# A change to a kernel

A Trainium2 kernel in Tile. Each change is traced through the code before it is run; then its result is given, and at the end why.

## The inputs

From the reference program:

~~~python
kernel_name = 'mk_gnn_resnorm_d1_gnn_r8_608c05'
~~~

The reference program's inputs, by name, type and shape:

~~~text
x: float32 [6250, 256]
src: int32 [200000]
dst: int32 [200000]
L0_gnn_W_gc: float32 [256, 256]
L0_gnn_b_gc: float32 [256]
L0_gnn_W_res: float32 [256, 256]
L0_gnn_b_res: float32 [256]
L0_gnn_Wg: float32 [256, 64]
L0_gnn_bg: float32 [64]
L0_gnn_w1: float32 [64, 256, 512]
L0_gnn_b1: float32 [64, 512]
L0_gnn_w2: float32 [64, 512, 256]
L0_gnn_b2: float32 [64, 256]
L0_gnn_gamma: float32 [256]
L0_gnn_beta: float32 [256]
~~~

## The kernel

This version passes the check below. Parts that the changes do not touch are left out, as marked.

~~~python
from contextlib import ExitStack
import concourse.bass as bass
import concourse.tile as tile
from concourse import mybir
from concourse.bass import ds
from concourse.masks import make_identity
from concourse._compat import with_exitstack
F32 = mybir.dt.float32
F32R = mybir.dt.float32r
BF16 = mybir.dt.bfloat16
FP16 = mybir.dt.float16
I32 = mybir.dt.int32
# ... lines 13 to 16 left out
PSUM = bass.MemoryType.PSUM
DRAM = bass.MemoryType.DRAM
DVE_E = mybir.EngineType.DVE
SP_E = mybir.EngineType.SP
PE_E = mybir.EngineType.PE
ACT_E = mybir.EngineType.Activation
N = 6250
TP = 125
NT = N // TP
D = 256
# ... lines 27 to 34 left out
WIN = 128
# ... lines 36 to 44 left out
SIZES = ((2, 416), (5, 384), (7, 320), (12, 288), (22, 256), (31, 224), (40, 192), (46, 160), (64, 128))
FIRST = max(s for r, s in SIZES)
MOST = -(-FIRST // 128)
HAVE = [max(r for r, s in SIZES if s > 128 * k) for k in range(1, MOST)]
ENDS = [r + sum(min(r, h) for h in HAVE) for r in HAVE]
COLS = E + sum(HAVE)
# ... lines 51 to 55 left out
def _place(r):
    return r + sum(min(r, h) for h in HAVE), 1 + sum(r < h for h in HAVE), next(s for a, s in SIZES if r < a)
# ... lines 58 to 60 left out
def _plan():
# ... lines 62 to 72 left out
    while 16.0 + 1.03 * (pe + (NGU - g) * 0.265) < (NGU - g) * 1.77:
# ... lines 74 to 88 left out
        dense.append((g, k, w, n))
# ... lines 90 to 92 left out
    while g < NGU:
# ... lines 94 to 96 left out
        gather.append((g, k))
# ... lines 98 to 112 left out
def gnn_moe_kernel(ctx, tc, x_in, src, dst, bases, nexts, firsts, parts, lasts, W_gc, b_gc, W_res, b_res, Wg, bg, w1, b1, w2, b2,
                   gamma, beta, out):
    nc = tc.nc
    V, S, G, T = nc.vector, nc.scalar, nc.gpsimd, nc.tensor
    def floor_div(o, v, by):
        V.tensor_scalar(o, v, 1.0 / by, 0.5 / by - 0.5, op0=ALU.mult, op1=ALU.add)
        V.tensor_scalar(o, o, MAGIC, MAGIC, op0=ALU.add, op1=ALU.subtract)
# ... lines 120 to 131 left out
    dram = ctx.enter_context(tc.tile_pool(name="dram", bufs=1, space=DRAM))
# ... lines 133 to 137 left out
    y_dram = dram.tile([2 * N + 128 * COLS, D], F32, name="y_dram")
    const = ctx.enter_context(tc.tile_pool(name="const", bufs=1))
# ... lines 140 to 142 left out
    G.iota(iota_f, pattern=[[1, 128]], base=0, channel_multiplier=0,
           allow_small_or_imprecise_dtypes=True)
# ... lines 145 to 151 left out
    G.iota(pidx, pattern=[[0, 1]], base=0, channel_multiplier=1,
           allow_small_or_imprecise_dtypes=True)
# ... lines 154 to 158 left out
    with tc.tile_pool(name="edges", bufs=1) as ep, ExitStack() as later:
# ... lines 160 to 171 left out
        some = ep.tile([1, 1], I32, name="some")
# ... lines 173 to 185 left out
        with tc.tile_pool(name="late", bufs=1) as lp, tc.tile_pool(name="both", bufs=2) as bp, \
                tc.tile_pool(name="deg", bufs=1) as dp, tc.tile_pool(name="hot", bufs=2) as hp, \
                tc.tile_pool(name="ld", bufs=2) as ld, \
                tc.tile_pool(name="ps_deg", bufs=1, space=PSUM) as ps_deg, \
                tc.tile_pool(name="ps_a", bufs=2, space=PSUM) as ps_a:
# ... lines 191 to 219 left out
            for k, w in enumerate((W_gc, W_res)):
# ... lines 221 to 228 left out
            for c, (g0, k, w, n) in enumerate(DENSE):
                if c == ND - 1 or DENSE[c + 1][2] != w:
                    G.memset(wide[:, DENSE[a][0]:g0 + k * n], float(w - 1))
                    wides.append((DENSE[a][0], g0 + k * n, w))
# ... lines 233 to 244 left out
            for k, values in enumerate((LOW, HIGH)):
                c = 0
                while c < NC:
                    m = 1
                    while c + m < NC and values[c + m] == values[c]:
                        m += 1
                    G.memset(limits[:, k, c:c + m], float(values[c]))
# ... lines 252 to 309 left out
            def placed():
# ... lines 311 to 314 left out
                T.transpose(pp, clip, ident)
# ... lines 316 to 319 left out
            def turned(t):
                pt = ps_a.tile([128, 2, TP], F32, name="pt")
                for k in range(2):
                    T.transpose(pt[:, k, :], state[t - t % 2][:, t % 2, k * 128:(k + 1) * 128], ident[:TP, :TP])
# ... lines 324 to 326 left out
            def project(t):
                pr = ps_a.tile([TP, 2 * D], F32, name="pr")
                for k in range(2):
                    T.matmul(pr, state["fT", t][:, k, :], wcat[:, k, :], start=(k == 0), stop=(k == 1))
# ... lines 331 to 351 left out
            off = [(S.activation, (keyg[:, g0 - GD:g0 - GD + k], dstf[:, g0:g0 + k], AF.Identity),
                    neg[:, ND + c:ND + c + 1]) for c, (g0, k) in enumerate(GATHER)]
            YR = 2 * N // 128
            def zero_rows(r, n):
                nc.sync.dma_start(out=y_dram[0:128 * YR, :].rearrange("(p r) d -> p r d", p=128)[:, r:r + n, :],
                                  in_=zeros[:, None, :D].to_broadcast([128, n, D]))
            turned(0)
            for i in range(NGR // CG):
# ... lines 360 to 384 left out
                for c in range(CG):
                    r = c % 2
                    T.matmul(degp[64 * r:64 * r + 64, :], hot_row[:, c // 2, :, r],
# ... lines 388 to 392 left out
                if i == 48:
                    zero_rows(YR - 1, 1)
                    nc.sync.dma_start(out=y_dram[128 * YR:2 * N, :], in_=zeros[:2 * N - 128 * YR, :D])
# ... lines 396 to 413 left out
            for k in range(2):
                T.matmul(pd, fold[:, k, :], dsb[:, k::2], start=(k == 0), stop=(k == 1))
# ... lines 416 to 431 left out
            T.transpose(pdm, dmax.to_broadcast([TP, 128]), ident[:TP, :TP])
# ... lines 433 to 436 left out
        def add_to_nodes(res, idx):
            G.indirect_dma_start(out=z_dram[:, :], out_offset=bass.IndirectOffsetOnAxis(ap=idx, axis=0),
                                 in_=res, in_offset=None, compute_op=ALU.add)
        with tc.tile_pool(name="xs", bufs=1) as xs, tc.tile_pool(name="hotg", bufs=2) as hg, \
                tc.tile_pool(name="res", bufs=1) as rsp, tc.tile_pool(name="rows", bufs=1) as rp, \
                tc.tile_pool(name="hotc", bufs=2) as hc, tc.tile_pool(name="cnt", bufs=1) as cp, \
                tc.tile_pool(name="ps_c", bufs=4, space=PSUM) as ps_c, \
                tc.tile_pool(name="ps_s", bufs=1, space=PSUM) as ps_s, \
                tc.tile_pool(name="ps_g", bufs=2, space=PSUM) as ps_g:
            counts = [cp.tile([128, NT, WIN], F32R, name=f"counts{i}") for i in range(2)]
            for i, t0, clear in [(0, t0, c) for t0, c in zip(range(0, NT - 10, 10), (V, G, V, G))] + \
# ... lines 448 to 451 left out
            for i in range(NR):
# ... lines 453 to 455 left out
                ring.append(r)
            def fetch(r, idx):
                G.indirect_dma_start(out=f32(r[:, :2 * D]), out_offset=None, in_=h_dram[:, :],
                                     in_offset=bass.IndirectOffsetOnAxis(ap=idx, axis=0))
            def add_rows(pg, r, hot, first, last):
                T.matmul(pg, hot, r[:, D:], start=first, stop=False)
                T.matmul(pg[:, :D], hot, r[:, :D], start=False, stop=last)
            def rows_of(col, name):
                to = rsp.tile([WIN, WIN], F32, name=name)
                V.tensor_scalar(to, iota_f, shift[:, col:col + 1], None, op0=ALU.is_equal)
                return to
            def sums_done(res, c):
                row = nc.values_load(base_i[0:1, c:c + 1], engines=(SP_E,), min_val=0, max_val=N,
                                     skip_runtime_bounds_check_because="at most N")
# ... lines 470 to 482 left out
            def left_edges():
# ... lines 484 to 487 left out
                T.transpose(pn, nmis[:, 0:1], ident)
# ... lines 489 to 497 left out
            groups = [(c, j, i) for c, (g0, k, w, n) in enumerate(DENSE) for j in range(n) for i in range(k)]
# ... lines 499 to 509 left out
            def count(g):
# ... lines 511 to 516 left out
                T.matmul(pc, los[g // PAIRS][:, r // 2, :, r % 2], hots.pop(g), start=(i == 0),
                         stop=(i == k - 1))
                if i == k - 1:
                    if j % 8 == 0:
                        _, live["at"] = nc.values_load_multi_w_load_instructions(
                            places[c:c + 1, j:j + 8], engines=(ACT_E, DVE_E), min_val=0, max_val=WIN - w,
                            skip_runtime_bounds_check_because="clipped to what the window leaves")
                    carried(1)
                    at, pc = live["at"][j % 8], pc.rearrange("p (t w) -> p t w", w=w)
                    if j == 0:
                        live["adds"], live["carry"], live["puts"] = [], [], []
                    if c == 0 and j == 0:
                        live["puts"].append(S.copy(counts[0][:, :, :w], pc).ins)
                    else:
                        if j == 0:
                            step = nc.values_load(step_i[0:1, c:c + 1], engines=(DVE_E,), min_val=0, max_val=WIN - 1,
                                                  skip_runtime_bounds_check_because="clipped to the window")
                            put = S.copy(counts[c % 2][:, :, 1:w], pc[:, :, 1:])
                            to, had = counts[c % 2][:, :, 0:1], counts[(c - 1) % 2][:, :, ds(step, 1)]
                        else:
                            put = S.copy(counts[c % 2][:, :, 1:][:, :, ds(at, w - 1)], pc[:, :, 1:])
                            to = had = counts[c % 2][:, :, ds(at, 1)]
                        for a in live["adds"]:
                            tc.declare_no_dep(put.ins, a, reason="other columns of the window")
                        live["carry"].append((to, pc[:, :, 0:1], had, j))
                        live["puts"].append(put.ins)
# ... lines 543 to 547 left out
            def carried(but):
                while len(live["carry"]) > but:
                    to, more, had, j = live["carry"].pop(0)
                    add = V.tensor_tensor(to, more, f32(had), ALU.add).ins
                    tc.add_manual_dep(add, live["puts"][j].name, SYNCED, reason="its bank, and the column of the part in front")
                    for a in live["puts"][j + 1:]:
                        tc.declare_no_dep(add, a, reason="columns behind it")
                    live["adds"].append(add)
            def multiply(c, t):
                sm, by = banks[c % 2][:, :D + 2], counts[c % 2][:TP, t, :]
                T.matmul(sm, by, hrow[:, t, D:], start=(t == 0), stop=False)
                T.matmul(sm[:, :D], by, hrow[:, t, :D], start=False, stop=(t == NT - 1))
# ... lines 560 to 565 left out
            def last_rows():
                pw, res = banks[(ND - 1) % 2][:, :D + 2], ends_met["dense"]
                T.matmul(pw, rows_of(ND, "overd"), ends_met["gather"], start=True, stop=True)
# ... lines 569 to 591 left out
            def x_turn(bank, xr, n):
                for u in range(n):
                    for k in range(2):
                        T.transpose(bank[:, (2 * u + k) * TP:(2 * u + k + 1) * TP], xr[:, u, k * 128:(k + 1) * 128],
# ... lines 596 to 599 left out
            def x_logits(bank, xT, n):
                for u in range(n):
                    for k in range(2):
                        T.matmul(bank[:TP, u * E:(u + 1) * E], xT[:, (2 * u + k) * TP:(2 * u + k + 1) * TP],
                                 wgate[:, k, :], start=(k == 0), stop=(k == 1))
            def x_top(bank, n, to, toi):
# ... lines 606 to 617 left out
                def copied():
                    V.tensor_copy(to, best[:, :n, :2])
# ... lines 620 to 654 left out
            def dense():
# ... lines 656 to 659 left out
                made_of = 1
                for q in range(HOTS - 1):
                    hot_of(q)
                    if q % 3 == 2:
                        halves(made_of)
                        made_of += 2
                S.activation(counts[0][:, NT - 10:, :], iota_f[:, None, :].to_broadcast([128, 10, WIN]), AF.Copy, scale=0.0)
                g, n = 0, DENSE[0][1] * DENSE[0][3]
                for g in range(n):
                    yield of_one_hots(0) / n, lambda g=g: count(g)
                    if g % 4 == 3:
                        yield 1.0, lambda t=made_of: halves(t)
                        made_of += 2
                for c in range(ND):
# ... lines 674 to 680 left out
                    for t in range(NT):
                        for g in todo.get(t, []):
                            yield us, lambda g=g: count(g)
                        if c == 0 and t % 2 == 0 and made_of < NT:
                            yield 1.0, lambda t=made_of: halves(t)
                            made_of += 2
                            if made_of > NT:
# ... lines 688 to 694 left out
            rows = [(i, g) for i, (g0, k) in reversed(list(enumerate(GATHER))) for g in range(g0, g0 + k)]
# ... lines 696 to 708 left out
            def gather(n):
# ... lines 710 to 722 left out
                if g == g0 + k - 1:
                    if not top:
                        T.matmul(live["pg"], live["overg"], ends_met["gather"], start=False, stop=True)
# ... lines 726 to 747 left out
            ge = later.enter_context(tc.tile_pool(name="gen", bufs=1))
# ... lines 749 to 751 left out
            with tc.For_i(0, n_groups, 1) as gi:
# ... lines 753 to 768 left out
                for k in range(2):
                    T.transpose(pe[:, k, :], ends[:, k:k + 1].to_broadcast([128, 128]), ident)
# ... lines 771 to 783 left out
                with tc.For_i(0, n_win, 1):
                    at = ge.tile([128, 1], F32, name="at")
                    V.tensor_sub(at, ends[:, 0:1], start)
# ... lines 787 to 791 left out
                    V.tensor_scalar(hot, iota_f, at, None, op0=ALU.is_equal)
# ... lines 793 to 812 left out
    ones = ctx.enter_context(tc.tile_pool(name="onepool", bufs=1)).tile([128, 128], F32, name="ones")
    V.memset(ones, 1.0)
    b1T = ctx.enter_context(tc.tile_pool(name="b1pool", bufs=1)).tile([128, 4, E], F32, name="b1T")
    xpool = ctx.enter_context(tc.tile_pool(name="xpool", bufs=1))
    x = xpool.tile([TP, NT, D], F32, name="x")
    rpool = ctx.enter_context(tc.tile_pool(name="route", bufs=1))
    ids = rpool.tile([128, COLS], I32, name="ids")
    dest = rpool.tile([128, COLS], I32, name="dest")
# ... lines 821 to 832 left out
    rtp = tc.tile_pool(name="rt", bufs=1)
# ... lines 834 to 842 left out
    going = [rt.tile([TP, E, n], BF16, name=f"going{k}") for k, n in enumerate((NA, NB))]
    for g, n in zip(going, (NA, NB)):
# ... lines 845 to 851 left out
    G.iota(dump, pattern=[[128, COLS]], base=2 * N + 1, channel_multiplier=1,
           allow_small_or_imprecise_dtypes=True)
# ... lines 854 to 864 left out
    for k, (r, s) in enumerate(SIZES):
# ... lines 866 to 869 left out
    with tc.tile_pool(name="xw", bufs=1) as xw, tc.tile_pool(name="xl", bufs=3) as xl, \
            tc.tile_pool(name="xt", bufs=4) as xt, \
            tc.tile_pool(name="ps_x", bufs=3, space=PSUM) as ps_x:
# ... lines 873 to 876 left out
        pick = [[rt.tile([TP, E, n], BF16, name=f"pick{j}{k}") for j in range(2)] for k, n in enumerate((NA, NB))]
        both = [rt.tile([TP, E, n], BF16, name=f"both{k}") for k, n in enumerate((NA, NB))]
        incl = [rt.tile([TP, E, n], BF16, name=f"incl{k}") for k, n in enumerate((NA, NB))]
# ... lines 880 to 893 left out
        def turn(t):
            pt = ps_x.tile([128, 2, TP], F32, name="ptx")
            for k in range(2):
                T.transpose(pt[:, k, :], x[:, t, k * 128:(k + 1) * 128], ident[:TP, :TP])
            turned[t] = xt.tile([128, 2, TP], F32, name="xT")
            S.copy(turned[t], pt)
        def route(t):
            pl = turned["pl"]
            for k in range(2):
                T.matmul(pl[:, t - ta, :], turned[t][:, k, :], wgate[:, k, :], start=(k == 0), stop=(k == 1))
        p0 = ps_x.tile([TP, D], F32, name="p0", bufs=1)
        assert tb - ta <= 8
        turned["pl"] = ps_x.tile([TP, tb - ta, E], F32, name="pl")
        with tc.manual_schedule():
            sums = {}
            for t0 in range(ta, tb, 2):
                n = min(2, tb - t0)
                z = xl.tile([TP, 2, D + 2], F32, name="z")
                node_dma(nc.sync, True, z[:, :n, :], node_rows(z_dram, t0, n))
                node_dma(nc.sync, True, x[:, t0:t0 + n, :], node_rows(r_dram, t0, n))
                sums[t0] = z
            nc.sync.dma_start(out=b1row, in_=b1)
            for a, b, o in spans[:-1]:
                picked(a, b, o)
            chosen(0)
            for t0, z in sums.items():
                n = min(2, tb - t0)
                V.tensor_tensor(x[:, t0:t0 + n, :], x[:, t0:t0 + n, :], bsum[:, None, :].to_broadcast([TP, n, D]),
                                ALU.add)
                s_in = xl.tile([TP, 2], F32, name="s_in")
                V.tensor_scalar_max(s_in[:, :n], z[:, :n, D], 1.0)
                S.activation(s_in[:, :n], s_in[:, :n], AF.Sqrt)
                V.reciprocal(s_in[:, :n], s_in[:, :n])
                for t in range(t0, t0 + n):
                    V.scalar_tensor_tensor(x[:, t, :], z[:, t - t0, :D], s_in[:, t - t0:t - t0 + 1], x[:, t, :],
                                           op0=ALU.mult, op1=ALU.add)
                    turn(t)
                    if t > ta + 1:
                        route(t - 2)
            for t in range(max(ta, tb - 2), tb):
                route(t)
            scanned(0)
            logit = xt.tile([TP, tb - ta, E], F32, name="logit")
            V.tensor_tensor(logit, turned["pl"], bgate[:, None, :].to_broadcast([TP, tb - ta, E]), ALU.add)
            best = xt.tile([TP, tb - ta, 8], F32, name="best")
            besti = xt.tile([TP, tb - ta, 8], U32, name="besti")
            for t in range(ta, tb):
                V.max(out=best[:, t - ta, :], in_=logit[:, t - ta, :])
                V.max_index(out=besti[:, t - ta, :], in_max=best[:, t - ta, :], in_values=logit[:, t - ta, :])
            V.tensor_copy(top[:, ta:tb, :], best[:, :, :2])
            V.tensor_copy(topi[:, ta:tb, :], besti[:, :, :2])
            for t in range(ta, tb):
                T.matmul(p0, ones[:TP, :TP], x[:, t, :], start=(t == ta), stop=(t == tb - 1))
            S.activation(c0, p0, AF.Copy, scale=1.0 / ((tb - ta) * TP))
            node_dma(nc.sync, False, x[:, ta:tb, :], node_rows(x_dram, ta, tb - ta))
            for a, b in ((0, ta), (tb, NT)):
                for t0 in range(a, b, 10):
                    n = min(10, b - t0)
                    node_dma(nc.sync, True, x[:, t0:t0 + n, :], node_rows(x_dram, t0, n))
        for k in range(4):
            pb = ps_x.tile([128, E], F32, name="pb", tag="pl")
            T.transpose(pb, b1row[:, k * 128:(k + 1) * 128], ident[:E, :E])
            S.copy(b1T[:, k, :], pb)
    with tc.using_default_side("right"):
        wp = ctx.enter_context(tc.tile_pool(name="wt", bufs=3))
        gx = ctx.enter_context(tc.tile_pool(name="gx", bufs=8))
    w1v = w1.rearrange("e (k p) h -> e p k h", p=128)
    w2v = w2.rearrange("e (k p) d -> e p k d", p=128)
    as_written = []
    def in_order(ins):
        if not as_written:
            tc.keep_in_program_order(ins)
    def first_weights(at):
        er = nc.values_load(at, engines=(SP_E, DVE_E), min_val=0, max_val=E - 1,
                            skip_runtime_bounds_check_because="an expert")
        w1s = wp.tile([128, 2, H], F32, name="w1s")
        in_order(nc.sync.dma_start(out=w1s, in_=w1v[ds(er, 1)].rearrange("o p k h -> (o p) k h")))
        b1c = gx.tile([128, 4], F32, name="b1c", bufs=4)
        V.tensor_copy(b1c, b1T[:, :, ds(er, 1)].rearrange("p c o -> p (c o)"))
        return w1s, b1c
    def second_weights(at):
        er = nc.values_load(at, engines=(SP_E,), min_val=0, max_val=E - 1,
                            skip_runtime_bounds_check_because="an expert")
        w2s = wp.tile([128, 4, D], F32, name="w2s")
        b2s = wp.tile([128, D], F32, name="b2s")
        in_order(nc.sync.dma_start(out=w2s, in_=w2v[ds(er, 1)].rearrange("o p k d -> (o p) k d")))
        in_order(nc.sync.dma_start(out=b2s, in_=b2[ds(er, 1), :].to_broadcast([128, D])))
        return w2s, b2s
    picked(*spans[-1])
    chosen(1)
    scanned(1)
    g2 = rt.tile([TP, NT], F32, name="g2")
    V.tensor_sub(g2, top[:, :, 1], top[:, :, 0])
    S.activation(g2, g2, AF.Exp)
    g1 = rt.tile([TP, NT], F32, name="g1")
    V.tensor_scalar(g1, g2, 1.0, None, op0=ALU.add)
    V.reciprocal(g1, g1)
    V.tensor_mul(gates[:, 1, :], g2, g1)
    V.tensor_copy(gates[:, 0, :], g1)
    both_r = rt.tile([TP, 2, NT], F32, name="both_r")
    EC = 10
    with tc.tile_pool(name="ps_r", bufs=1, space=PSUM) as ps_r, tc.manual_schedule(engines={PE_E}):
        cps = ps_r.tile([128, 3, E], F32, name="cps")
        for k, n in enumerate((NA, NB)):
            T.matmul(cps[:TP, 0, :], ones_b[:TP, :TP], incl[k][:, :, n - 1], start=(k == 0), stop=(k == 1))
        def ranks(k, e0, n):
            m = (NA, NB)[k]
            rk = ps_r.tile([TP, n, m], F32, name="rk", bufs=7, padded_shape=[TP, 512 // m, m])
            T.matmul(rk, upto_b[:TP, :TP], both[k][:, e0:e0 + n, :], start=True, stop=False)
            T.matmul(rk, ones_b[:TP, :TP], incl[k][:, e0:e0 + n, :], start=False, stop=False)
            if k:
                T.matmul(rk, ones_b[:TP, :TP], incl[0][:, e0:e0 + n, NA - 1:].to_broadcast([TP, n, m]), start=False,
                         stop=False)
            return rk, k, e0, n, m
        assert NA * EC <= 512 and NB * E <= 512
        parts = [(0, e0, min(EC, E - e0)) for e0 in range(0, E, EC)] + [(1, 0, E)]
        early = [ranks(*a) for a in parts[:3]]
        cnt = rt.tile([TP, E], F32, name="cnt")
        V.tensor_copy(cnt, cps[:TP, 0, :])
        scr = rt.tile([TP, E], F32, name="scr")
        own = rt.tile([E, 1], F32, name="own")
        V.scalar_tensor_tensor(scr[:E], cnt[:E], 1.0, ident[:E, :E], op0=ALU.mult, op1=ALU.mult, accum_out=own)
        more_of = rt.tile([E, 1], F32, name="more_of")
        V.scalar_tensor_tensor(scr[:E], cnt[:E], own, ones[:E, :E], op0=ALU.is_gt, op1=ALU.mult, accum_out=more_of)
        place = rt.tile([E, 1], F32, name="place")
        V.scalar_tensor_tensor(scr[:E], cnt[:E], own, lower, op0=ALU.is_equal, op1=ALU.mult, accum_out=place)
        V.tensor_add(place, place, more_of)
        first_b = rt.tile([E, 1], F32, name="first_b")
        for k, h in enumerate(HAVE):
            V.scalar_tensor_tensor(first_b, place, float(h), first_b if k else place, op0=ALU.min, op1=ALU.add)
        T.transpose(cps[:, 1, :], first_b.to_broadcast([E, 128]), ident[:E, :E])
        at_place = rt.tile([E, E], F32, name="at_place")
        V.tensor_scalar(at_place, iota_f[:E, :E], place, None, op0=ALU.is_equal)
        T.matmul(cps[:, 2, :], number, at_place, start=True, stop=True)
        place_b = rt.tile([1, E], BF16, name="place_b")
        V.tensor_copy(place_b, cps[0:1, 1, :])
        V.tensor_copy(order, cps[0:1, 2, :])
        tmp = rt.tile([TP, 2, E, NT], F32, name="tmp")
        for a in parts:
            rk, k, e0, n, m = early.pop(0) if early else ranks(*a)
            T.matmul(rk, step_b, place_b[:, e0:e0 + n, None].to_broadcast([1, n, m]), start=False, stop=True)
            for j in range(2):
                V.tensor_tensor(tmp[:, j, e0:e0 + n, NA * k:NA * k + m], rk, pick[k][j][:, e0:e0 + n, :], ALU.mult)
        n = E
        while n > 2:
            n //= 2
            V.tensor_add(tmp[:, :, :n, :], tmp[:, :, :n, :], tmp[:, :, n:2 * n, :])
        V.tensor_add(both_r, tmp[:, :, 0, :], tmp[:, :, 1, :])
        slots_of = rt.tile([E, 1], F32, name="slots_of")
        V.scalar_tensor_tensor(scr[:E, :len(SIZES)], falls[:, 0, :], place, falls[:, 1, :], op0=ALU.is_gt,
                               op1=ALU.mult, accum_out=slots_of)
        over = rt.tile([E, 1], F32, name="over")
# ... lines 1046 to 1051 stand in the diff
        if k < 2:
            seconds_of.append(second_weights(order[0:1, r:r + 1]))
    floor_div(past, both_r, STEP)
    rank = rt.tile([TP, 2, NT], F32, name="rank")
    V.scalar_tensor_tensor(rank, past, -float(STEP), both_r, op0=ALU.mult, op1=ALU.add)
    floor_div(blk, rank, 128)
    V.scalar_tensor_tensor(inb, blk, -128.0, rank, op0=ALU.mult, op1=ALU.add)
    lack = rt.tile([TP, 2, NT], F32, name="lack")
    for k, c in enumerate(ENDS):
        V.scalar_tensor_tensor(lack, past, float(c), lack if k else blk, op0=ALU.is_ge, op1=ALU.add)
    col = rt.tile([TP, 2, NT], F32, name="col")
    V.scalar_tensor_tensor(col, past, 1.0, blk, op0=ALU.add, op1=ALU.add)
    V.scalar_tensor_tensor(col, lack, float(MOST), col, op0=ALU.is_lt, op1=ALU.mult)
    blk_b = rt.tile([TP, 2, NT], BF16, name="blk_b")
    V.tensor_scalar(blk_b, col, -1.0, None, op0=ALU.add)
    V.tensor_scalar(valid, rank, float(CAP), None, op0=ALU.is_lt)
    TB = 10
    def table(pool, id_t, id_p, blk_b, n):
        for t0 in range(0, NT, TB):
            for j in range(2):
                shape = [TP, TB // 2, 128, 2]
                q = pool.tile(shape, BF16, name="q")
                V.tensor_tensor(q, inb[:, j, t0:t0 + TB].rearrange("p (c r) -> p c r", r=2)[:, :, None, :]
                                .to_broadcast(shape), iota_2[:TP, None, :, :].to_broadcast(shape), ALU.is_equal)
                q_p = pool.tile(shape, BF16, name="q_p")
                S.activation(q_p, q, AF.Copy, scale=digit[:, j:j + 1])
                q_t = pool.tile(shape, BF16, name="q_t")
                V.tensor_tensor(q_t, q, tile_b[:, t0:t0 + TB].rearrange("p (c r) -> p c r", r=2)[:, :, None, :]
                                .to_broadcast(shape), ALU.mult)
                shape = [TP, TB // 2, n, 2]
                cols = pool.tile(shape, BF16, name="cols")
                V.tensor_tensor(cols, blk_b[:, j, t0:t0 + TB].rearrange("p (c r) -> p c r", r=2)[:, :, None, :]
                                .to_broadcast(shape), iota_2[:TP, None, :n, :].to_broadcast(shape), ALU.is_equal)
                for i in range(TB):
                    t = t0 + i
                    edge = dict(start=(t == 0 and j == 0), stop=(t == NT - 1 and j == 1))
                    T.matmul(id_t, q_t[:, i // 2, :, i % 2], cols[:, i // 2, :, i % 2], **edge)
                    T.matmul(id_p, q_p[:, i // 2, :, i % 2], cols[:, i // 2, :, i % 2], **edge)
    def tokens(pool, id_t, id_p, dump, n, ids, dest):
        idp = pool.tile([128, n], F32, name="idp")
        S.copy(idp, id_p)
        idf = pool.tile([128, n], F32, name="idf")
        V.scalar_tensor_tensor(idf, id_t, float(2 * TP), idp, op0=ALU.mult, op1=ALU.add)
        V.tensor_scalar(idp, idf, -1.0, 0.0, op0=ALU.add, op1=ALU.max)
        floor_div(idp, idp, 2)
        V.tensor_copy(ids, idp)
        V.scalar_tensor_tensor(idp, idf, 0.0, dump, op0=ALU.is_equal, op1=ALU.mult)
        V.scalar_tensor_tensor(dest, idf, -1.0, idp, op0=ALU.add, op1=ALU.add)
    with tc.tile_pool(name="rt2", bufs=2) as rt2, \
            tc.tile_pool(name="ps_id", bufs=1, space=PSUM) as ps_id, \
            tc.tile_pool(name="ps_l", bufs=1, space=PSUM) as ps_l:
        id_t = ps_id.tile([128, COLS], F32, name="id_t")
        id_p = ps_id.tile([128, COLS], F32, name="id_p")
        table(rt2, id_t, id_p, blk_b, COLS)
        for a, b, o in spans:
            V.tensor_mul(gates[:, :, a:b], gates[:, :, a:b], valid[:, :, o:o + b - a])
        tokens(rt, id_t, id_p, dump, COLS, ids, dest)
        pn = ps_l.tile([128, 1], F32, name="pn")
        T.matmul(pn, ones[:E], over, start=True, stop=True)
        V.tensor_scalar(nleft, pn[0:1, :], 0.0, None, op0=ALU.is_gt)
    rtp.__exit__(None, None, None)
    fpool = ctx.enter_context(tc.tile_pool(name="fpool", bufs=1))
    fb = fpool.tile([TP, NT, D], F32, name="fb")
    gam = fpool.tile([TP, D], F32, name="gam")
    nc.scalar.dma_start(out=gam, in_=bcast_rows(gamma, TP))
    bet = fpool.tile([TP, D], F32, name="bet")
    nc.scalar.dma_start(out=bet, in_=bcast_rows(beta, TP))
    with tc.tile_pool(name="ex", bufs=2) as xp, \
            tc.tile_pool(name="ps_t", bufs=1, space=PSUM) as ps_t, \
            tc.tile_pool(name="ps_h", bufs=4, space=PSUM) as ps_h, \
            tc.tile_pool(name="ps_y", bufs=2, space=PSUM) as ps_y:
        written = []
        def free_of_last(w):
            written.append(w)
            n = len(written)
            last = n == COLS
            if n > AHEAD and not last:
                for u in written[-AHEAD:-1]:
                    tc.declare_no_dep(w, u, reason="different rows of y_dram")
                tc.add_manual_dep(w, written[-AHEAD - 1].name, SYNCED, reason="the fourth write before")
            if last:
                for u in written[-AHEAD - 1:-1]:
                    tc.add_manual_dep(w, u.name, SYNCED, reason="all writes before")
        def kept(really):
            def start(**kw):
                w = G.indirect_dma_start(**kw)
                return tc.keep_in_program_order(w) if really else w
            return start
        def rows_in(idc, m, static=True):
            xgs = []
            for k, at in enumerate(idc):
                n = min(128, m - k * 128)
                xg = gx.tile([128, D], F32, name="xg")
                kept(static)(out=xg[:n], out_offset=None, in_=x_dram[:, :],
                             in_offset=bass.IndirectOffsetOnAxis(ap=at[:n], axis=0))
                xgs.append(xg)
            return xgs
        def turned_in(xgs, m):
            pt = ps_t.tile([128, 2, 512], F32, name="pte")
            for k, xg in enumerate(xgs):
                n = min(128, m - k * 128)
                for kk in range(2):
                    T.transpose(pt[:, kk, k * 128:k * 128 + n], xg[:n, kk * 128:(kk + 1) * 128], ident[:n, :n])
            xgT = xp.tile([128, 2, FIRST], F32, name="xgT")
# ... lines 1156 to 1162 stand in the diff
                    T.matmul(ph[:, :m], w1s[:, kk, c * 128:(c + 1) * 128], xgT[:, kk, :m], start=(kk == 0),
# ... lines 1164 to 1169 stand in the diff
                py = ps_y.tile([128, D], F32, name="py")
# ... lines 1171 to 1183 stand in the diff
            w2s, b2s = second_weights(at)
            hT, pieces = first_layer(w1s, b1_e, turned_in(rows_in(idc, m, False), m), m)
            for run in pieces + second_layer(w2s, b2s, hT, to, m, False):
                run()
        def columns(tab, e):
# ... lines 1189 to 1198 stand in the diff
                if 0 <= e < E - EARLY:
                    rows.append(rows_in(columns(ids, e + EARLY), slots_of_turn[e + EARLY]))
                first, second = [], []
                if e + 1 < E:
# ... lines 1203 to 1209 stand in the diff
                    xgTs.append(turned_in(rows[e + 2], slots_of_turn[e + 2]))
                if e % 4 == 0 and e < NT:
                    xs = x[:, e:min(e + 4, NT), :]
                    V.tensor_tensor(xs, xs, c0[:, None, :].to_broadcast([TP, min(4, NT - e), D]), ALU.subtract)
                for k in range(4):
                    for run in second[k:k + 1] + first[2 + k:3 + k]:
                        run()
                if e % 4 == 1 and e > 4 and e // 4 * 4 - 4 < NT:
                    t0 = e // 4 * 4 - 4
                    n = min(4, NT - t0)
                    G.tensor_tensor(fb[:, t0:t0 + n, :], fb[:, t0:t0 + n, :],
                                    bet[:, None, :].to_broadcast([TP, n, D]), ALU.add)
        def ahead(e):
            if e % 4 == 2:
                t0 = e // 4 * 4
                n = min(4, NT - t0)
                if n > 0:
                    for a, b in ((0, 112), (112, TP)):
                        nc.sync.dma_start(out=fb[a:b, t0:t0 + n, :], in_=node_rows(x_in, t0, n)[a:b])
            if e + 2 < E:
                seconds_of.append(second_weights(order[0:1, turns[e + 2]:turns[e + 2] + 1]))
            if e + 3 < E:
                firsts_of.append(first_weights(order[0:1, turns[e + 3]:turns[e + 3] + 1]))
        with tc.manual_schedule(engines={PE_E, ACT_E, DVE_E, SP_E}):
            as_written.append(True)
            slotted()
            as_written.clear()
        n_left = nc.values_load(nleft, min_val=0, max_val=1,
                                skip_runtime_bounds_check_because="a flag")
        with tc.For_i(0, n_left, 1), tc.tile_pool(name="all", bufs=1) as ap:
            with tc.For_i(0, E, 1) as r:
                mine = ap.tile([TP, 2, NT], F32, name="mine")
                V.tensor_scalar(mine, past, first_of[:, ds(r, 1)], None, op0=ALU.is_equal)
                V.tensor_mul(mine, mine, valid)
                V.scalar_tensor_tensor(mine, blk, 1.0, mine, op0=ALU.add, op1=ALU.mult)
                mine_b = ap.tile([TP, 2, NT], BF16, name="mine_b")
                V.tensor_scalar(mine_b, mine, -1.0, None, op0=ALU.add)
                id_t = ps_h.tile([128, FIRST], F32, name="id_h", tag="ph")[:, :FULL]
                id_p = ps_y.tile([128, D], F32, name="id_y", tag="py")[:, :FULL]
                table(ap, id_t, id_p, mine_b, FULL)
                ids8 = ap.tile([128, FULL], I32, name="ids8")
                dest8 = ap.tile([128, FULL], I32, name="dest8")
                tokens(ap, id_t, id_p, dump8, FULL, ids8, dest8)
                with tc.For_i(0, FULL, 1) as i:
                    idc = xp.tile([128, 1], I32, name="idc")
                    V.tensor_copy(idc, ids8[:, ds(i, 1)])
                    to = xp.tile([128, 1], I32, name="toc")
                    V.tensor_copy(to, dest8[:, ds(i, 1)])
                    expert(order[0:1, ds(r, 1)], [idc], [to], 128)
    y_rows = y_dram[0:2 * N, :].rearrange("(n j) d -> n (j d)", j=2)
    with tc.tile_pool(name="fin", bufs=1) as fp, tc.tile_pool(name="gat", bufs=8) as gp, \
            tc.tile_pool(name="fl", bufs=2) as fl, \
            tc.tile_pool(name="ps_m", bufs=1, space=PSUM) as ps_m, tc.manual_schedule():
        eps = fp.tile([TP, 2], F32, name="eps")
        V.memset(eps, LN_EPS)
        S.activation(eps[:, 1:2], eps[:, 0:1], AF.Sqrt)
        pm = ps_m.tile([TP, D], F32, name="pm")
        pv = ps_m.tile([TP, D], F32, name="pv")
        for t0 in range(0, NT, 2):
            yr = gp.tile([TP, 2, 2, D], F32, name="yr")
            node_dma(nc.sync, True, yr.rearrange("p t j d -> p t (j d)"), node_rows(y_rows, t0, 2))
            for t in range(t0, t0 + 2):
                for j in range(2):
                    V.scalar_tensor_tensor(x[:, t, :], yr[:, t - t0, j, :], gates[:, j, t:t + 1], x[:, t, :],
                                           op0=ALU.mult, op1=ALU.add)
            sq = fl.tile([TP, 2, D], F32, name="sq", bufs=4)
            S.activation(sq, x[:, t0:t0 + 2, :], AF.Square)
            for t in range(t0, t0 + 2):
                T.matmul(pm, ones[:TP, :TP], x[:, t, :], start=(t == 0), stop=(t == NT - 1))
            for t in range(t0, t0 + 2):
                T.matmul(pv, ones[:TP, :TP], sq[:, t - t0, :], start=(t == 0), stop=(t == NT - 1))
        mean = fp.tile([TP, D], F32, name="mean")
        V.tensor_scalar(mean, pm, 1.0 / N, None, op0=ALU.mult)
        msq = fp.tile([TP, D], F32, name="msq")
        V.tensor_mul(msq, mean, mean)
        scale = fp.tile([TP, D], F32, name="scale")
        V.scalar_tensor_tensor(scale, pv, 1.0 / N, msq, op0=ALU.mult, op1=ALU.subtract)
        V.tensor_scalar(scale, scale, 0.0, BN_EPS, op0=ALU.max, op1=ALU.add)
        S.activation(scale, scale, AF.Sqrt)
        V.reciprocal(scale, scale)
        V.tensor_mul(scale, scale, gam)
        less = fp.tile([TP, D], F32, name="less")
        V.tensor_mul(less, mean, scale)
        part = {}
        groups, t0 = [], 0
        for n in [1, 2, 3] + [5] * ((NT - 10) // 5) + [3, 1]:
            groups.append((t0, n))
            t0 += n
        assert t0 == NT
        def scaled(t0, n):
            xs, fs = x[:, t0:t0 + n, :], fb[:, t0:t0 + n, :]
            V.tensor_tensor(xs, xs, scale[:, None, :].to_broadcast([TP, n, D]), ALU.mult)
            V.tensor_tensor(fs, fs, less[:, None, :].to_broadcast([TP, n, D]), ALU.subtract)
        def sums(t0, n):
            lm = fl.tile([TP, 5], F32, name="lm", bufs=3)
            for t in range(n):
                V.scalar_tensor_tensor(x[:, t0 + t, :], x[:, t0 + t, :], 1.0, fb[:, t0 + t, :], op0=ALU.mult,
                                       op1=ALU.add, accum_out=lm[:, t:t + 1])
            V.tensor_scalar(lm[:, :n], lm[:, :n], -1.0 / D, None, op0=ALU.mult)
            part[t0] = lm
        def squares(t0, n):
            ssq = fl.tile([TP, 5], F32, name="ssq", bufs=3)
            for t in range(n):
                sq = fl.tile([TP, D], F32, name="sq2")
                S.activation(sq, x[:, t0 + t, :], AF.Square, bias=part[t0][:, t:t + 1],
                             accum_out=ssq[:, t:t + 1])
            S.activation(ssq[:, :n], ssq[:, :n], AF.Sqrt, scale=1.0 / D, bias=eps[:, 0:1])
            part["ssq", t0] = ssq
        def rows_out(t0, n):
            rs, lm = part.pop(("ssq", t0)), part.pop(t0)
            V.reciprocal(rs[:, :n], rs[:, :n])
            V.tensor_mul(lm[:, :n], lm[:, :n], rs[:, :n])
            o = fl.tile([TP, 5, D], F32, name="o")
            for t in range(n):
                S.activation(o[:, t, :], x[:, t0 + t, :], AF.Identity, scale=rs[:, t:t + 1], bias=lm[:, t:t + 1])
            node_dma(nc.sync, False, o[:, :n, :], node_rows(out, t0, n))
        for i, g in enumerate(groups):
            scaled(*g)
            sums(*g)
            squares(*g)
            if i:
                rows_out(*groups[i - 1])
        rows_out(*groups[-1])
_INS = ["x", "src", "dst"] + ["L0_gnn_" + n for n in (
    "W_gc", "b_gc", "W_res", "b_res", "Wg", "bg", "w1", "b1", "w2", "b2", "gamma", "beta")]
def kernel(**inputs):
    import numpy as _np
    import concourse.bacc as _bacc
    import concourse.tile as _tile
    from concourse import mybir as _mybir
    from concourse.bass_utils import run_bass_kernel_spmd as _run
    nc = _bacc.Bacc("TRN2", target_bir_lowering=False, num_devices=1)
    arrays, args = {}, []
    def put(name, a):
        arrays[f"in_{name}_dram"] = a
        args.append(nc.dram_tensor(f"in_{name}_dram", a.shape, _mybir.dt.from_np(a.dtype), kind="ExternalInput").ap())
    for name in _INS:
        a = _np.ascontiguousarray(inputs[name])
        if name in ("src", "dst"):
            p = _np.full((NGR * 128,), N if name == "src" else PAD, a.dtype)
            p[:NE] = a
            a = _np.ascontiguousarray(p.reshape(NGR, 128).T)
        put(name, a)
        if name == "dst":
# ... lines 1354 to 1364 left out
            for c, (g0, k, w, n) in enumerate(DENSE):
# ... lines 1366 to 1375 left out
~~~

## The check

Each version is built for the chip and then run in the instruction-level simulator with its race detector on. The run must end, and the outputs must be finite and agree with the reference within bounds. A version can fail by a data race, a semaphore race, a deadlock, NaN or inf, wrong values, a read of memory that it has not written, or a refusal by the build. The simulator fills memory that was never written with NaN and refuses most reads of bytes that still belong to an earlier tile. Tile gives a tile its slot at its first write; tiles of one tag take their slots in the order in which the code first writes them, while other ready work may be reordered; a deadlock over slots is found when the kernel is built.

## Change 1, to the kernel above

~~~diff
--- before.py
+++ after.py
@@ -1046,6 +1046,9 @@
         V.tensor_tensor(over, own, slots_of, ALU.is_gt)
     kinds = list(zip([0] + HAVE[::-1], HAVE[::-1] + [E]))
     turns = [r for _, r in sorted(((r - a + 0.5) / (b - a), r) for a, b in kinds for r in range(a, b))]
+    halves_of = [r for r in turns if 0 < _place(r)[2] % 128 <= 64]
+    beside = dict(zip(halves_of[::2], halves_of[1::2]))
+    turns = [q for r in turns if r not in beside.values() for q in ([r, beside[r]] if r in beside else [r])]
     firsts_of, seconds_of = [], []
     for k, r in enumerate(turns[:3]):
         firsts_of.append(first_weights(order[0:1, r:r + 1]))
@@ -1156,7 +1159,8 @@
             V.tensor_copy(xgT[:, :, :m], pt[:, :, :m])
             return xgT
         def first_layer(w1s, b1_e, xgT, m):
-            hT = xp.tile([128, 4, FIRST], F32, name="hT")
+            hT = hT_of[made_of[0] % 3]
+            made_of[0] += 1
             def piece(c):
                 ph = ps_h.tile([128, FIRST], F32, name="ph")
                 for kk in range(2):
@@ -1164,6 +1168,26 @@
                              stop=(kk == 1))
                 S.activation(hT[:, c, :m], ph[:, :m], AF.Gelu, bias=b1_e[:, c:c + 1])
             return hT, [lambda c=c: piece(c) for c in range(4)]
+        made_of = [0]
+        hT_of = [xp.tile([128, 4, MOST * 128 - 64], F32, name=f"hT{i}", bufs=1) for i in range(3)]
+        for hT in hT_of:
+            G.memset(hT, 0.0)
+        def write_rows(py, at, n, b2s, to, ordered, static):
+            ys = xp.tile([128, D], F32, name="ys", bufs=6)
+            V.tensor_add(ys[:n], py[at:at + n], b2s[at:at + n])
+            w = kept(ordered)(out=y_dram[:, :], out_offset=bass.IndirectOffsetOnAxis(ap=to[:n], axis=0),
+                              in_=ys[:n], in_offset=None)
+            if static:
+                free_of_last(w.ins)
+        def side_by_side(es):
+            py = ps_y.tile([128, D], F32, name="py")
+            for c in range(4):
+                for i, e in enumerate(es):
+                    k = slots_of_turn[e] // 128
+                    T.matmul(py[64 * i:64 * i + 64], hTs[e][:, c, k * 128:k * 128 + 64], seconds_of[e][0][:, c, :],
+                             start=(c == 0), stop=(c == 3))
+            for i, e in enumerate(es):
+                write_rows(py, 64 * i, slots_of_turn[e] % 128, seconds_of[e][1], columns(dest, e)[-1], False, True)
         def second_layer(w2s, b2s, hT, to, m, static):
             def block(k):
                 n = min(128, m - k * 128)
@@ -1171,13 +1195,7 @@
                 for c in range(4):
                     T.matmul(py[:n], hT[:, c, k * 128:k * 128 + n], w2s[:, c, :], start=(c == 0),
                              stop=(c == 3))
-                ys = xp.tile([128, D], F32, name="ys", bufs=6)
-                V.tensor_add(ys[:n], py[:n], b2s[:n])
-                w = kept(k == 0 and static)(out=y_dram[:, :],
-                                         out_offset=bass.IndirectOffsetOnAxis(ap=to[k][:n], axis=0),
-                                         in_=ys[:n], in_offset=None)
-                if static:
-                    free_of_last(w.ins)
+                write_rows(py, 0, n, b2s, to[k], k == 0 and static, static)
             return [lambda k=k: block(k) for k in range(len(to))]
         def expert(at, idc, to, m):
             w1s, b1_e = first_weights(at)
@@ -1189,10 +1207,10 @@
             c, n, m = _place(turns[e])
             return [tab[:, c + k:c + k + 1] for k in range(n)]
         slots_of_turn = [_place(r)[2] for r in turns]
+        hTs = []
         def slotted():
             rows = [rows_in(columns(ids, e), slots_of_turn[e]) for e in range(EARLY)]
             xgTs = [turned_in(rows[0], slots_of_turn[0])]
-            hTs = []
             for e in range(-1, E):
                 if e >= 0:
                     ahead(e)
@@ -1203,7 +1221,11 @@
                     hT, first = first_layer(*firsts_of[e + 1], xgTs[e + 1], slots_of_turn[e + 1])
                     hTs.append(hT)
                 if e >= 0:
-                    second = second_layer(*seconds_of[e], hTs[e], columns(dest, e), slots_of_turn[e], True)
+                    alone = turns[e] not in beside and turns[e] not in beside.values()
+                    to = columns(dest, e)
+                    second = second_layer(*seconds_of[e], hTs[e], to if alone else to[:-1], slots_of_turn[e], True)
+                    if turns[e] in beside.values():
+                        second.append(lambda e=e: side_by_side((e - 1, e)))
                 for run in first[:2]:
                     run()
                 if e + 2 < E:
~~~

### Trace

1. The hunks, in order.
- Hunk 1: `halves_of`, `beside`, and `turns` reordered so that paired ranks are adjacent.
- Hunk 2: `hT` comes from `hT_of[made_of[0] % 3]`, not from tag `hT`.
- Hunk 3: three tiles `hT0..2` of `[128, 4, MOST*128-64]`, bufs=1, zeroed by GpSimd; helper `write_rows`; `side_by_side` writes two 64-partition halves of one `py` tile (`ps_y`, tag `py`, bufs=2).
- Hunk 4: `block` calls `write_rows` with `at=0`.
- Hunk 5: `hTs` moves outside `slotted`.
- Hunk 6: paired turns drop their last block; the second of a pair appends `side_by_side((e-1, e))`.

2. Constants. `FIRST = 416`, `MOST = 4`, so the `hT` width is 448. `HAVE`: sizes above 128 end at rank 46, above 256 at 12, above 384 at 2, so `[46, 12, 2]`. `kinds` closes on E and `SIZES` ends at 64, so E = 64 and `COLS = 124`.

3. Who is paired? Remainders mod 128: 416→32 (ranks 0,1), 384→0, 320→64 (5,6), 288→32 (7..11), 256→0, 224→96, 192→64 (31..39), 160→32 (40..45), 128→0. That is 2+2+5+9+6 = 24 ranks, 12 pairs, none left over. The new `turns` still holds all 64 ranks once.
Sort keys: ranks 0,1 at .25,.75; ranks 5..11 at .35,.45,…,.95; ranks 31..45 at (r−11.5)/34 = .574, .603, .632, .662, …. The order begins 0,5,6,7,31,32,33,8,34,35,36,9,1 (equal keys .75, rank 1 first: 1 then 9). First pairs: (0,5), (6,7), (31,32), (33,8). A paired turn always has at least two columns, so `to[:-1]` is never empty.

4. Is the 64-wide read of `hT` in bounds and written? The read is `k*128 : k*128+64`, `k = slots // 128`. For 416: 384..448, exactly the width. For 320: 256..320. For 288: 256..320, with 288..320 not written by this turn; for 160: 128..192, with 160..192 unwritten. `G.memset(hT, 0.0)` covers these first, and afterwards they hold finite Gelu values of an earlier turn in the same tile. They feed output partitions `64*i+32 .. 64*i+64` only, and `write_rows` reads `py[at:at + n]` with n = 32. These rows go nowhere.

5. Does the rotation overwrite an `hT` still needed? `first_layer` is called at e = −1 for turn 0, so turn j uses `hT_of[j % 3]`. In trip e the pieces write turn e+1, and `side_by_side` reads turns e−1 and e: three distinct residues. Trip e+1 writes turn e+2 into the tile of e−1, after the pair's matmuls in program order, a dependency on one tile that Tile tracks. After 64 calls `made_of` is 64, so `expert` in the loop uses `hT1` and reads only `[:128]`, which it writes itself.

6. Does every closure run? `for k in range(4): second[k:k + 1]` runs four at most. A second-of-pair with 4 columns has 3 blocks plus the pair: 4. Writes per pair: two dropped, two issued, so `free_of_last` is still called 124 times and `n == COLS` is reached. `columns(dest, e)[-1]` is the dropped column, with `to[:n]` matching `ys[:n]`.

7. Can the two groups in one bank clear each other's bits? Issue order: c=0 i=0 `start`, c=0 i=1 `start`, then c=1.. without. `py` is 256 fp32, 1 KiB, one bank. The Trainium skill, "PSUM — Partial Sum Buffer", states that a first matmul clears bits only on the quadrants it writes and that groups in different quadrants of a bank are independent. i=0 writes quadrants 0,1 and i=1 quadrants 2,3, so both sums accumulate all four terms. Both contract over 128 partitions from partition 0, so they are column tiles, and they land in disjoint quadrants. The output start 64 is one of the legal tile positions, and `degp[64 * r:64 * r + 64, :]` shows the builder taking that form.

8. Is `V.tensor_add(ys[:n], py[64:64+n], b2s[64:64+n])` legal? One PSUM input, one SBUF input, both starting at partition 64; the output starts at 0. The Trainium skill, "VectorE: DVE Perf Modes", has the back end compare the start partitions of SBUF inputs, and the hang needs two SBUF inputs; only `b2s` is one. It treats the output's quadrant as a separate quantity. With n ≤ 64 the range ends at 128 at most. `b2s` is broadcast to 128 partitions, so rows 64.. hold the bias of the right expert. A builder check on the partition shift is not settled by the printed lines.

9. Do the weight slots suffice? Tags `w2s` and `b2s` have 3 slots (`wt`, bufs=3). Before the loop, turns 0 and 1 are loaded. `ahead(e)` opens trip e and loads turn e+2. With a pair (e−1, e), trip e reads `seconds_of[e-1]` and `seconds_of[e]`, turn e+1 is already loaded, and e+2 is a fourth tile. Its DMA on SP needs the slot of turn e−1, which is released only after `side_by_side` later in trip e. SP is in the manual schedule, so everything behind that DMA on SP waits too.

10. Does this wait close a cycle? Behind it on SP in trip e: `b2s(e+2)`, then `first_weights(e+3)`: the `values_load` on SP and DVE, the `w1s` DMA, and on DVE `V.tensor_copy(b1c, ...)`. DVE runs as written, so the `b1c` copy precedes the trip's `tensor_add`s. Its inputs are `b1T`, `order` through DVE's own register, and a `b1c` slot (bufs=4; turns e+1, e+2, e+3 live, turn e−1 long freed). None of these depends on the SP DMA. PE in trip e needs `w1s(e+1)`, issued in trip e−2, `w2s(e-1)` and `w2s(e)`, issued earlier, and `xg` rows gathered by GpSimd. Where e−2 also ends a pair, that SP wait was released in trip e−2 by the same argument. So `side_by_side` and its two adds complete, slots of e−1 are freed, and SP goes on. The result is a stall of SP; this assumes the two engines load `er` separately, and how `values_load` does so is not printed.

11. GpSimd neighbours. The pair's scatters use `ordered=False`, as blocks k>0 did; each waits on its `ys` and on the fourth write before. The Pool add on `fb` in trip e (e%4==1) reads rows loaded in `ahead(e-3)`, which precedes that trip's weight loads on SP. `py` slots: one tile replaces two, each read before the tile two later is written.

12. Space. Before: 2 × 4 × 416 × 4 = 13312 B. After: 3 × 4 × 448 × 4 = 21504 B, growth 8192 B. Printed residents: `x` and `fb` 102400; `wt` 3 × (4096 + 4096 + 1024) = 27648 with H = 512; `xg` 8192; `ys` 6144; `xgT` 6656; `hT` 21504; `c0`, `gam`, `bet`, `ids`, `dest`, `b1T`, `ones` about 5600; pool `all` about 9000. The sum is near 187000 against about 212992 usable; `const` is left out, so the total cannot be closed. PSUM stays at 2+4+2 = 8 banks.

13. Weighing. No fault is certain. The fourth live `w2s`/`b2s` tile is the riskiest point: it would be a build deadlock only if DVE or PE waited on SP's blocked queue, and the printed lines show no such edge. Next come the partition-shifted add and the space total. The riskiest new access, the 64-wide read past `m`, is closed by `G.memset(hT, 0.0)`. The version is expected to pass.

Verdict before the run: it passes the check (chance of passing: 66 in 100).

### Result

The version deadlocked.

~~~text
DeadlockException: Deadlock detected!
Tile w2s_19640 (needed by I-19642, InstDMACopy from kernel.py::979) is waiting for a slot of tag 'w2s' (without tag= or offset=, a tile's tag is its name) of pool 'wt' (bufs=3); all of that tag's slots are held by w2s_19430, w2s_19495, w2s_19566.
Tile xg_19931 (needed by I-19934, InstDMACopy from kernel.py::1140) is waiting for a slot of tag 'xg' (without tag= or offset=, a tile's tag is its name) of pool 'gx' (bufs=8); all of that tag's slots are held by xg_19578, xg_19652, xg_19656, xg_19737, xg_19808, xg_19812, xg_19877, xg_19881.
Tile py_19703 (needed by I-19704, InstMatmult from kernel.py::1187) is waiting for a slot of tag 'py' (without tag= or offset=, a tile's tag is its name) of pool 'ps_y' (bufs=2); all of that tag's slots are held by py_19675, py_19689.
If the tiles on a line above must be live at the same time, raise bufs= for their tag or give some of them another tag.
  line 1394, in kernel: with _tile.TileContext(nc) as tc:
~~~

## Trying a fix

`w2s_19640`, the load of turn e+2 in `ahead(e)`, waits while `w2s_19430`, `w2s_19495` and `w2s_19566` hold turns e-1, e and e+1. The new `side_by_side((e - 1, e))` keeps turn e-1 until late in trip e. Its matmul waits for `py_19703`; `py_19675` and `py_19689` are the two blocks in front, held until their `V.tensor_add`. DVE reaches those adds only past `first_weights`, whose `values_load` names SP and DVE together and stands behind the blocked DMA. Likely that load ties DVE to SP, the assumption step 10 left open, which closes the cycle. `xg_19931` is GpSimd running ahead against the stopped PE. A repair can put this load behind the pair's last use. A fourth slot would also do, but costs 5120 bytes per partition against an unclosed total.

~~~diff
--- before.py
+++ after.py
@@ -1237,4 +1237,6 @@
                     for run in second[k:k + 1] + first[2 + k:3 + k]:
                         run()
+                if 0 <= e < E - 2 and turns[e] in beside.values():
+                    seconds_of.append(second_weights(order[0:1, turns[e + 2]:turns[e + 2] + 1]))
                 if e % 4 == 1 and e > 4 and e // 4 * 4 - 4 < NT:
                     t0 = e // 4 * 4 - 4
@@ -1249,5 +1251,5 @@
                     for a, b in ((0, 112), (112, TP)):
                         nc.sync.dma_start(out=fb[a:b, t0:t0 + n, :], in_=node_rows(x_in, t0, n)[a:b])
-            if e + 2 < E:
+            if e + 2 < E and turns[e] not in beside.values():
                 seconds_of.append(second_weights(order[0:1, turns[e + 2]:turns[e + 2] + 1]))
             if e + 3 < E:
~~~

In a trip that ends a pair, the e+2 load now follows every use of turn e-1, so three slots of `w2s` and `b2s` suffice and SP and DVE meet no forward wait. `seconds_of` is still filled in turn order: entry e+2 before `ahead(e + 1)`. The guard `0 <= e` keeps `turns[-1]` out. No space is added. Left over are faults that the deadlock hid: the shifted add and the half-bank matmuls. Chance of passing: 80 in 100.

The patched version passed the check.

The run confirms that loading turn e+2 behind the pair's last use removes the deadlock. The open points of the forecast, the shifted add, the half-bank matmuls and the space total, passed too; the patched version was not run on a chip. The patch keeps the pairing and moves only this load.

## Why change 1 failed

The rule comes from the message: tiles that must be live together need as many slots. Where a prefetch runs in a manually ordered region, every read that frees its slot must also come before it, or be free of everything queued behind it.

In the kernel before the change, turn e-1's weights were last read in trip e-1, so the slot came free without work from trip e.

The link through `values_load` is inferred; no run tested it alone.

On a chip. The build stops while the instructions are being ordered, so no program exists and nothing reaches a chip.

On a chip. The build stops while the instructions are being ordered, so no program exists and nothing reaches a chip.

The trace in hindsight. Step 9 counted four live tiles for three slots correctly. Step 10 ruled the cycle out on an assumption it admitted, and declared "None of these depends on the SP DMA", although one `values_load` call names both `SP_E` and `DVE_E`. It also never followed `py`: with bufs=2 and two blocks ahead of the pair, `side_by_side` cannot start until VectorE moves. Of `py`, step 11 checked only that each tile is read before reuse. Step 13 then said "the printed lines show no such edge", while the shared load is the printed candidate.

Step 3 lists "9,1" before correcting itself; the later pairs are (36,1) and (9,37). The order it gives is that of `halves_of`, not of `turns`: `turns` begins with rank 12, and the first pair, (0,5), stands at turns 14 and 15. No second fault showed: the partition-shifted add and the shared bank remain in the patched version, which passes in the simulator. Step 12 left the space total open, and the patched version adds no tile to it and builds.

To carry over. When a change delays the last read of a prefetched tile into the next trip, recount the live tiles of that tag at the prefetch. If they exceed `bufs` in a manually ordered region, follow every instruction behind the blocked DMA, a `values_load` shared with another engine included, and treat an unverified link as open.
